# A change to a kernel

A Trainium2 kernel in raw Bass. Each change is traced through the code before it is run; then its result is given, and at the end why.

## The inputs

From the reference program:

~~~python
kernel_name = 'mk_early_fusion_d1_tok_img1024_r4_9fe0ab'
~~~

The reference program's inputs, by name, type and shape:

~~~text
x: float32 [64, 3, 224, 224]
txt: float32 [64, 32, 256]
L0_tok_W_embed: float32 [768, 256]
L0_tok_b_embed: float32 [256]
L0_tok_pos_embed: float32 [1, 196, 256]
L0_attn_Wq: float32 [256, 256]
L0_attn_Wk: float32 [256, 256]
L0_attn_Wv: float32 [256, 256]
L0_attn_Wo: float32 [256, 256]
L0_attn_bo: float32 [256]
L0_ffn_w_up: float32 [1024, 256]
L0_ffn_w_down: float32 [256, 1024]
~~~

## The kernel

This version passes the check below. Parts that the changes do not touch are left out, as marked.

~~~python
from contextlib import ExitStack
import numpy as np
import concourse.bass as bass
from concourse import mybir
ALU = mybir.AluOpType
ACT = mybir.ActivationFunctionType
AX = mybir.AxisListType
F32 = mybir.dt.float32
F32R = mybir.dt.float32r
F16 = mybir.dt.float16
BF16 = mybir.dt.bfloat16
B, C, SIDE, PATCH = 64, 3, 224, 16
NS = SIDE // PATCH
NPATCH = NS * NS
TXT = 32
S = NPATCH + TXT
R = S // 2
RP1 = NPATCH - R
D, H, HD, FF = 256, 16, 16, 1024
NPAIR = B // 2
T2 = 2 * S
TP = 2 * NPATCH
PROWS = 2 * C * NS
PCOLS = PATCH * SIDE
NFF = FF // 128
NXG = [(0, 5), (5, 10), (10, 14)]
VW = 2 * HD
Q4 = 4
SW = S + R
# ... lines 30 to 36 stand in the diff
PER = {"pix": 6, "emb": 2, "up": 8, "o": 2, "ht": 2, "xt": 2, "qk": 4, "v": 2, "ss": 1,
       "dn": 2, "x2t": 2, "mt": 2}
LAG = {"pix": 0, "emb": 0, "ht": 0, "xt": 0, "qk": 0, "v": 1, "o": 3, "x2t": 3, "up": 3,
       "ss": 3, "dn": 3}
MTLAG = (1, 2)
def lag(name, k):
    return MTLAG[k] if name == "mt" else LAG[name]
NDENSE = len(DENSE)
assert NDENSE % 3 == 0
def build(nc, x, txt, w_embed, b_embed, pos, wqkvo, bo, w_upT, w_downT, out):
    with ExitStack() as ctx:
# ... lines 48 to 55 left out
        posb = sb("posb", [R, 2, D], F32)
        borow = sb("borow", [R, D], F32)
        we = [sb("we_hi", [128, 6, D], F32R), sb("we_lo", [128, 6, D], F32R)]
        wa = [sb("wa_hi", [128, 4, 2, D], F32R), sb("wa_lo", [128, 4, 2, D], F32R)]
        wup = sb("wup", [128, 2, FF], BF16)
        wdn = sb("wdn", [128, NFF, D], BF16)
        tern = sb("tern", [128, 8], F32)
        pix = sb("pix", [PROWS, PCOLS], F32)
        pT = [sb("pT_hi", [128, 2, 2 * C * NPATCH], F32R), sb("pT_lo", [128, 2, 2 * C * NPATCH], F32R)]
        hT = sb("hT", [128, 2, TP], F32)
        h = sb("h", [128, 4, 4 * D], F32)
        st1 = sb("st1", [R, 4, 6], F32)
        mv1 = sb("mv1", [R, 4, 2], F32)
        rstd1 = sb("rstd1", [R, 4], F32)
        ve1 = sb("ve1", [R, 4], F32)
        exps = sb("exps", [R, 2, 4], F32)
        aT = [sb("aT_hi", [128, 2, T2], F32R), sb("aT_lo", [128, 2, T2], F32R)]
        ct = [sb("ct_hi", [128, 2, T2], F32R), sb("ct_lo", [128, 2, T2], F32R)]
# ... lines 74 to 86 left out
        rs = sb("rs", [128, 2, S], F32)
        cx = sb("cx", [128, 2, T2], F32)
        raw = sb("raw", [128, 2, 2, S], F32)
        xn = sb("xn", [R, 4 * D], F32)
        st2 = sb("st2", [R, 4, 6], F32)
        mv2 = sb("mv2", [R, 4, 2], F32)
        nb1 = sb("nb1", [R, 4], F32)
# ... lines 94 to 108 left out
        brow = xn[:, 0:D]
        dense = ctx.enter_context(nc.psum_tensor("dense", [128, 3, 512], F32))
        score = ctx.enter_context(nc.psum_tensor("score", [128, 4, 512], F32))
        pvps = ctx.enter_context(nc.psum_tensor("pvps", [128, 512], F32))
# ... lines 113 to 116 left out
        pe = {n: sem("pe_" + n) for n in ["pix", "emb", "ht", "xt", "qk", "v", "s", "st", "pv", "mt",
                                          "o", "x2t", "up", "ss", "dn", "init"]}
        a = {n: sem("a_" + n) for n in ["ro", "pix", "emb", "xt", "q", "v0", "exp", "mt", "raw",
                                        "ct", "x2t", "gelu", "sq", "w", "xn", "xn2"]}
        v = {n: sem("v_" + n) for n in ["pix", "h", "st1", "mv1", "nb", "ve1", "ve2", "rm2", "sc2", "rms", "cx", "xt", "km",
                                        "max", "m0", "mr", "m1", "m2", "rs", "ones", "ct", "h2", "st2",
                                        "mv2", "nb2", "x2t", "gl", "accl", "ss", "fin", "w"]}
        p = {n: sem("p_" + n) for n in ["mask", "gl", "bo", "rstd1", "pw2", "acc", "ss", "w"]}
        def began(pair):
            return not isinstance(pair, int) or pair >= 0
        def count(per, pair, k):
            return (min(pair, NPAIR - 1) if isinstance(pair, int) else pair) * per + k
        def apart(eng):
            eng.sem_inc(s_apart, 1)
        released = {"pix": v["pix"], "emb": a["emb"], "ht": v["h"], "xt": v["xt"],
                    "v": a["v0"], "o": v["h2"], "x2t": v["x2t"], "up": a["gelu"],
                    "ss": v["ss"], "dn": v["fin"], "mt": a["mt"]}
        def live(pair):
            return not isinstance(pair, int) or 0 <= pair < NPAIR
        def emptied(pair, name, k):
            m, back = DENSE.index((name, k)) - 3, 0
            while back < 3:
                if m < 0:
                    m, back = m + NDENSE, back + 1
                other, j = DENSE[m]
                if other != "spare":
                    before = pair + (lag(name, k) - back - lag(other, j))
                    if live(before):
                        if other == "qk":
                            return (v["km"] if j % 2 else a["q"]), count(2, before, j // 2 + 1)
                        return released[other], count(PER[other], before, j + 1)
                m -= 3
            return a["w"], 1
# ... lines 150 to 164 left out
        def bank_of(name, k):
            return dense[:, DENSE.index((name, k)) % 3]
        def hi_view(ap2d):
            return ap2d.bitcast(BF16)[:, 1::2]
        def col(blk, b):
            return b * S + blk * R
# ... lines 171 to 180 left out
        def _(sp):
            for i, (dst, src) in enumerate([
# ... lines 183 to 187 left out
                sp.dma_start(dst, src).then_inc(s_w, 16)
            xp = x.rearrange("b c (n q) w -> (b c n) (q w)", q=PATCH)
            def load_pixels(pair):
                sp.dma_start(pix[:], xp[bass.ds(pair * PROWS, PROWS), :]).then_inc(s_pix, 16)
            load_pixels(0)
            def store_result(pair, hs, blk):
                if live(pair):
                    sp.wait_ge(v["fin"], count(2, pair, blk + 1))
                    sp.dma_start(out[bass.ds(pair * 2, 2), blk * R:blk * R + R].rearrange("b r d -> r b d"),
                                 h[0:R, hs, 2 * D * blk:2 * D * blk + 2 * D].rearrange(
                                     "p (b d) -> p b d", b=2)).then_inc(s_out, 16)
            def repack(pair, k):
# ... lines 200 to 202 left out
                if k >= 2:
                    sp.wait_ge(v["cx"], count(4, pair, k - 1))
                    apart(sp)
                elif began(pair - 1):
                    sp.wait_ge(v["ct"], count(2, pair - 1, 2))
                    apart(sp)
                for y in range(2):
                    half = slice(64 * y, 64 * y + 64)
                    sp.dma_start(rs[half, k % 2], raw[1:128:2, k % 2, y]).then_inc(s_cx[k % 2], 16)
                    sp.dma_start(cx[half, c, b * S:b * S + S], raw[0:128:2, k % 2, y]).then_inc(s_cx[k % 2], 16)
            def step(t, hs):
# ... lines 214 to 216 left out
                if live(t):
# ... lines 218 to 220 left out
                    if began(t - 4):
                        sp.wait_ge(s_out, count(32, t - 4, 32))
                    sp.dma_start(h[RP1:R, hs, 2 * D:4 * D].rearrange("p (b d) -> p b d", b=2),
# ... lines 224 to 228 left out
                store_result(t - 3, (hs + 1) % 4, 0)
                store_result(t - 3, (hs + 1) % 4, 1)
# ... lines 231 to 235 left out
        def _(eng):
            def mm(*args, **kw):
                return nc.tensor.matmul(*args, **kw)
            def three(ps, stat, mov, start, stop):
                mm(ps, stat[0], mov[0], start=start, stop=False)
                mm(ps, stat[0], mov[1], start=False, stop=False)
                return mm(ps, stat[1], mov[0], start=False, stop=stop)
# ... lines 243 to 246 left out
            def pixels(pair, k):
                eng.wait_ge(*emptied(pair, "pix", k))
                ps = bank_of("pix", k)
# ... lines 250 to 252 left out
                for i, n in enumerate(range(n0, n1)):
                    last = nc.tensor.transpose(ps[:, i * PROWS:(i + 1) * PROWS],
                                               patches[:, ph, n], ident[0:PROWS, 0:PROWS])
                last.then_inc(pe["pix"], 1)
            def embed(pair, m, ph):
                if ph == 0:
                    eng.wait_ge(*emptied(pair, "emb", m))
                eng.wait_ge(v["pix"], count(6, pair, 3 * ph + 3))
                o = bank_of("emb", m)[:, 0:TP].rearrange("p (b n) -> p b n", b=2)
                for c in range(C):
                    mov = [q[:, ph].rearrange("p (b c n) -> p b c n", b=2, c=C)[:, :, c] for q in pT]
                    stat = [w[:, 2 * c + ph, m * 128:m * 128 + 128] for w in we]
                    last = three(o, stat, mov, ph == 0 and c == 0, ph == 1 and c == 2)
                if ph == 1:
                    last.then_inc(pe["emb"], 1)
            def hidden_rows(pair, blk):
                eng.wait_ge(*emptied(pair, "ht", blk))
                ps = bank_of("ht", blk)
# ... lines 271 to 273 left out
                for b in range(2):
                    for m in range(2):
                        c0 = b * NPATCH + blk * R
                        last = nc.tensor.transpose(ps[0:w, b * D + m * 128:b * D + m * 128 + 128],
                                                   hT[:, m, c0:c0 + w], ident[:])
                last.then_inc(pe["ht"], 1)
            def to_columns(pair, name, m, src):
                eng.wait_ge(*emptied(pair, name, m))
                ps = bank_of(name, m)
                for blk in range(2):
                    for b in range(2):
                        c0 = (2 * blk + b) * D + m * 128
                        last = nc.tensor.transpose(ps[:, col(blk, b):col(blk, b) + R], src[:, c0:c0 + 128],
                                                   ident[0:R, 0:R])
                last.then_inc(pe[name], 1)
            def queries_keys(pair, k):
                eng.wait_ge(*emptied(pair, "qk", k))
                ps = bank_of("qk", k)
                if k == 0:
                    eng.wait_ge(v["xt"], count(2, pair, 2))
                for c in range(2):
# ... lines 295 to 310 stand in the diff
                if m == 0:
                    eng.wait_ge(v["x2t"], count(2, pair, 2))
                for c in range(2):
                    for i in range(2):
                        last = mm(ps[:, 0:T2], wup[:, c, m * 128:m * 128 + 128], xT2[i][:, c],
                                  start=(c == 0 and i == 0), stop=(c == 1 and i == 1))
                last.then_inc(pe["up"], 1)
            def sum_squares(pair):
                eng.wait_ge(*emptied(pair, "ss", 0))
                ps = bank_of("ss", 0)
                eng.wait_ge(v["accl"], count(1, pair, 1))
                for j in range(4):
                    c0 = col(j // 2, j % 2)
                    mm(ps[0:R, j:j + 1], hi_view(acc[:, c0:c0 + R]), onesb[:, 0:1], start=True, stop=False)
                    last = mm(ps[0:R, j:j + 1], accl[:, c0:c0 + R], onesb[:, 0:1], start=False, stop=True)
                last.then_inc(pe["ss"], 1)
            def down(pair, blk, part):
                if part == 0:
                    eng.wait_ge(*emptied(pair, "dn", blk))
                    if blk == 0:
                        eng.wait_ge(v["gl"], count(5, pair, 5))
                        eng.wait_ge(p["gl"], count(3, pair, 3))
                b = part // 2
                c0 = col(blk, b)
                ps = bank_of("dn", blk)[0:R, b * D:b * D + D]
                for m in range(4 * (part % 2), 4 * (part % 2) + 4):
                    mm(ps, hi_view(g[:, m, c0:c0 + R]), wdn[:, m], start=(m == 0), stop=False)
                    last = mm(ps, gl[:, m, c0:c0 + R], wdn[:, m], start=False, stop=(m == NFF - 1))
                if part == 3:
                    last.then_inc(pe["dn"], 1)
            def quad(i):
                return slice(32 * i, 32 * i + 32)
            def scores_columns(t, u, k):
# ... lines 344 to 349 left out
                if r == 0:
                    eng.wait_ge(a["mt"], count(2, pair, b + 1))
# ... lines 352 to 355 left out
                for kb in range(2):
                    c0 = b * S + kb * R
                    for i in range(4):
                        last = mm(score[0:R, i, kb * S:S + kb * R], km[quad(i), buf, m, par, c0:c0 + R],
                                  qs[quad(i), buf, m, c0:b * S + S], start=False, stop=True,
                                  skip_group_check=True)
                last.then_inc(pe["st"], 1)
            def scores_rows(t, u, k):
# ... lines 364 to 369 left out
                for qb in range(2):
                    for i in range(4):
                        mm(score[0:R, i, qb * R:qb * S + R], qs[quad(i), 1 - u, m, b * S + qb * R:b * S + qb * R + R],
                           km[quad(i), 1 - u, m, par, b * S:b * S + R + qb * R], start=True, stop=False,
                           skip_group_check=True)
                for i in range(4):
                    o = score[0:R, i, 0:SW].rearrange("p (x w) -> p x w", w=R)[:, 0:3:2]
                    last = mm(o, identb[0:R, 0:R], cmask[0:R].rearrange("p (o w) -> p o w", o=1).broadcast_to([R, 2, R]),
                              start=False, stop=True, skip_group_check=True)
                last.then_inc(pe["s"], 1)
            def weighted_values(pair, par, gi):
# ... lines 381 to 386 left out
                elif gi == 0 and began(pair - 1):
# ... lines 388 to 390 left out
                for kb in range(2):
                    for i in range(4):
                        last = mm(pvps[quad(i), half * S + kb * R:half * S + S],
                                  vp[:, par, 2 * kb + b, 8 * (r // 2) + 2 * i + half],
                                  P_[:, i, kb * S:S + kb * R], start=(kb == 0), stop=(kb == 1),
                                  skip_group_check=True)
                last.then_inc(pe["pv"], 1)
            def maxima_rows(pair, b):
                eng.wait_ge(v["m2"], count(2, pair, b + 1))
                eng.wait_ge(*emptied(pair, "mt", b))
                for qb in range(2):
                    last = nc.tensor.transpose(bank_of("mt", b)[:, 0:256].bitcast(BF16)[:, qb * R:qb * R + R],
                                               mp[:, b, qb].rearrange("p i c -> p (i c)"), identb[0:R, 0:R])
                last.then_inc(pe["mt"], 1)
            def step(t, hs):
                u = hs % 2
                A, Bm, Cc, Dd = live(t), live(t - 1), live(t - 2), live(t - 3)
# ... lines 408 to 421 stand in the diff
                        pixels(t, 5)
                    if A and k == 2:
                        embed(t, 0, 1)
                    if Dd and k == 2:
                        eng.wait_ge(a["xn2"], count(4, t - 3, 4))
                        to_columns(t - 3, "x2t", 0, xn)
                        to_columns(t - 3, "x2t", 1, xn)
                    if Dd and k == 3:
                        for m in range(3, 8):
                            up(t - 3, m)
                    if A and k == 4:
# ... lines 433 to 439 stand in the diff
                    if Dd and k == 6:
# ... lines 441 to 455 stand in the diff
                    pair, gi = (t - 2, k + 2) if k < 6 else (t - 1, k - 6)
                    if live(pair):
                        weighted_values(pair, u if k < 6 else 1 - u, gi)
                    if A and k == 0:
# ... lines 460 to 465 stand in the diff
                        up(t - 3, 0)
                        up(t - 3, 1)
                        up(t - 3, 2)
                    if A and k == 3:
                        embed(t, 1, 0)
                        embed(t, 1, 1)
                    if Bm and k == 4:
                        maxima_rows(t - 1, 0)
                    if Dd and k == 4:
                        down(t - 3, 0, 0)
# ... lines 476 to 481 stand in the diff
            act = nc.scalar.activation
            gf = g[:].rearrange("p a b -> p (a b)")
            eng.wait_ge(s_w, 16 * 7)
            act(we[0][:].rearrange("p a b -> p (a b)"), gf[:, 0:1536], ACT.Copy).then_inc(a["w"], 1)
            act(wa[0][:].rearrange("p a b c -> p (a b c)"), gf[:, 1536:3584], ACT.Copy).then_inc(a["w"], 1)
            def reorder(pair, ph):
                if ph == 0:
                    eng.wait_ge(s_pix, count(16, pair, 16))
                    if began(pair - 4):
# ... lines 491 to 493 left out
                    if began(pair - 1):
                        eng.wait_ge(pe["pix"], count(6, pair - 1, 6))
                half = PCOLS // 2
                act(patches[:, ph].rearrange("p n (q w) -> p q n w", q=8),
                    pix[:, ph * half:ph * half + half].rearrange("p (q n w) -> p q n w", q=8, n=NS),
                    ACT.Copy).then_inc(a["ro"], 1)
            def pixels_hi(pair, k):
                n0, n1 = NXG[k % 3]
                eng.wait_ge(pe["pix"], count(6, pair, k + 1))
                if k == 0:
                    if began(pair - 1):
                        eng.wait_ge(pe["emb"], count(2, pair - 1, 2))
                src = bank_of("pix", k)[:, 0:(n1 - n0) * PROWS].rearrange("p (n r) -> p r n", r=PROWS)
                dst = pT[0][:, k // 3].rearrange("p (r n) -> p r n", n=NS)[:, :, n0:n1]
                act(dst, src, ACT.Copy).then_inc(a["pix"], 1)
            def hi_part(name, m, dst, pair):
                eng.wait_ge(pe[name], count(2, pair, m + 1))
                act(dst[:, m], bank_of(name, m)[:, 0:T2], ACT.Copy).then_inc(a[name], 1)
            def exponential(t, k):
# ... lines 513 to 517 left out
                elif began(pair - 1):
# ... lines 519 to 522 left out
            def gelu(pair, m):
                eng.wait_ge(pe["up"], count(8, pair, m + 1))
                if m == 0:
                    if began(pair - 1):
                        eng.wait_ge(pe["dn"], count(2, pair - 1, 2))
                act(g[:, m], bank_of("up", m)[:, 0:T2], ACT.Gelu).then_inc(a["gelu"], 1)
            def square(pair, m):
# ... lines 530 to 532 left out
                elif m == 0 and began(pair - 1):
                    eng.wait_ge(p["acc"], count(7, pair - 1, 7))
                act(sq[:, m % 4], g[:, m], ACT.Square).then_inc(a["sq"], 1)
            def queries(pair, u, m):
                eng.wait_ge(pe["qk"], count(4, pair, 2 * m + 1))
                if began(pair - 2):
                    eng.wait_ge(pe["st"], count(8, pair - 2, 8))
                act(qs[:, u, m], bank_of("qk", 2 * m)[:, 0:T2], ACT.Copy).then_inc(a["q"], 1)
            def value_rows(pair, u, blk):
                eng.wait_ge(pe["v"], count(2, pair, blk + 1))
                if blk == 0 and began(pair - 2):
                    eng.wait_ge(pe["pv"], count(8, pair - 2, 8))
                dst = vp[:, u, 2 * blk:2 * blk + 2].rearrange("p b e c -> p (b e) c")[:, :, 0:VW:2]
                act(dst, bank_of("v", blk)[0:R, 0:2 * D].rearrange("p (e c) -> p e c", c=HD),
                    ACT.Copy).then_inc(a["v0"], 1)
            def normalized(src, dst, scale, bias, s_out_, s_bias, pair):
                eng.wait_ge(s_bias, count(1, pair, 1))
                for j in range(4):
                    act(dst[:, j * D:j * D + D], src[:, j * D:j * D + D], ACT.Identity,
                        bias=bias[:, j:j + 1], scale=scale[:, j:j + 1]).then_inc(s_out_, 1)
            def maxima(pair, b):
                eng.wait_ge(pe["mt"], count(2, pair, b + 1))
                if began(pair - 1):
                    eng.wait_ge(pe["st"], count(8, pair - 1, 4 * b + 4))
# ... lines 557 to 562 stand in the diff
                    eng.wait_ge(s_cx[k % 2], count(128, pair, 64))
                elif began(pair - 1):
                    eng.wait_ge(s_cx[k % 2], count(128, pair - 1, 128))
                act(raw[:, k % 2].rearrange("p y s -> p (y s)"), pvps[:, 0:T2], ACT.Copy).then_inc(a["raw"], 1)
            def hidden_columns(pair, m):
                eng.wait_ge(pe["emb"], count(2, pair, m + 1))
                if m == 0 and began(pair - 1):
                    eng.wait_ge(pe["ht"], count(2, pair - 1, 2))
                act(hT[:, m], bank_of("emb", m)[:, 0:TP], ACT.Copy).then_inc(a["emb"], 1)
            reorder(0, 0)
            reorder(0, 1)
            def step(t, hs):
                u = hs % 2
# ... lines 576 to 583 stand in the diff
                        pixels_hi(t, 3)
                        pixels_hi(t, 4)
                        pixels_hi(t, 5)
                    if A and k == 2:
                        hidden_columns(t, 0)
                    if Dd and k == 2:
                        if began(t - 4):
                            eng.wait_ge(pe["up"], count(8, t - 4, 8))
                        hi_part("x2t", 0, xT2[0], t - 3)
                        hi_part("x2t", 1, xT2[0], t - 3)
                    if Dd and k == 3:
                        for m in range(8):
                            gelu(t - 3, m)
                            if 3 <= m < 7:
                                square(t - 3, m - 3)
                    if A and k == 4:
# ... lines 600 to 622 stand in the diff
                        eng.wait_ge(pe["xt"], count(2, t - 1, 2))
                        normalized(h[0:R, (hs + 1) % 4], xn, sc2[:], nb2, a["xn2"], v["nb2"], t - 3)
                    if Dd and k == 3:
                        square(t - 3, 4)
# ... lines 627 to 632 stand in the diff
                    if A and k == 6:
                        if began(t - 1):
# ... lines 635 to 642 stand in the diff
                        unscaled(pair, gi // 2)
                    if following and k in (6, 7):
                        reorder(t + 1, k - 6)
            steps(step, eng)
        @block.vector
        def _(eng):
            tt, ts = nc.vector.tensor_tensor, nc.vector.tensor_scalar
# ... lines 650 to 671 left out
            ts(tern[:, 2:4], dense[:, 0, 0:2], 0.5 / (D * FF), None, ALU.mult).then_inc(v["w"], 1)
            ts(tern[:, 4:6], dense[:, 0, 0:2], -0.5 / (D * FF), None, ALU.mult).then_inc(v["w"], 1)
            eng.wait_ge(v["w"], 5)
            for i, (src, dst) in enumerate(((hf, wup[:].rearrange("p a b -> p (a b)")),
                                            (h2f, wdn[:].rearrange("p a b -> p (a b)")))):
                below = gf[:, 0:2048]
                if i == 0:
                    eng.wait_ge(a["w"], 2)
                    tt(we[1][:].rearrange("p a b -> p (a b)"), gf[:, 0:1536],
                       we[0][:].bitcast(F32).rearrange("p a b -> p (a b)"), ALU.subtract).then_inc(v["w"], 1)
                    tt(wa[1][:].rearrange("p a b c -> p (a b c)"), gf[:, 1536:3584],
                       wa[0][:].bitcast(F32).rearrange("p a b c -> p (a b c)"), ALU.subtract).then_inc(v["w"], 1)
# ... lines 684 to 686 left out
                ts(below, src, tern[:, 4 + i:5 + i], None, ALU.is_lt).then_inc(v["w"], 1)
# ... lines 688 to 691 left out
                nc.vector.scalar_tensor_tensor(out=dst, in0=src, scalar=tern[:, 2 + i:3 + i], in1=below,
                                               op0=ALU.is_gt, op1=ALU.subtract).then_inc(v["w"], 1)
            tt(posb[:], posb[:], brow.rearrange("p (o d) -> p o d", o=1).broadcast_to([R, 2, D]),
               ALU.add).then_inc(v["w"], 1)
            eng.wait_ge(v["w"], 12)
            def pixels_lo(pair, k):
                n0, n1 = NXG[k % 3]
                eng.wait_ge(a["pix"], count(6, pair, k + 1))
                src = bank_of("pix", k)[:, 0:(n1 - n0) * PROWS].rearrange("p (n r) -> p r n", r=PROWS)
                hi, lo = [q[:, k // 3].rearrange("p (r n) -> p r n", n=NS)[:, :, n0:n1] for q in
                          (pT[0][:].bitcast(F32), pT[1])]
                tt(lo, src, hi, ALU.subtract).then_inc(v["pix"], 1)
            def lo_part(name, m, hi, lo, pair):
                eng.wait_ge(a[name], count(2, pair, m + 1))
                tt(lo[:, m], bank_of(name, m)[:, 0:T2], hi[:, m], ALU.subtract).then_inc(v[name], 1)
            def collect(pair, k):
                b, c = divmod(k, 2)
                eng.wait_ge(s_cx[k % 2], count(128, pair, 64 * (k // 2) + 64))
                nc.vector.reciprocal(rs[:, k % 2], rs[:, k % 2]).then_inc(v["rs"], 1)
# ... lines 711 to 719 stand in the diff
                    if began(pair - 1):
                        eng.wait_ge(pe["dn"], count(2, pair - 1, 2))
                tt(gl[:, m], g[:, m], hi_view(g[:, m]), ALU.subtract).then_inc(v["gl"], 1)
            def residual(pair, hs, blk):
                eng.wait_ge(pe["o"], count(2, pair, blk + 1))
                if blk == 0:
                    eng.wait_ge(p["bo"], count(4, pair, 4))
                w = slice(2 * D * blk, 2 * D * blk + 2 * D)
                tt(h[0:R, hs, w], bank_of("o", blk)[0:R, 0:2 * D], h[0:R, hs, w], ALU.add).then_inc(v["h2"], 1)
            def moments(src, st, mv, s_st, s_mv, pair):
                for j in range(4):
                    eng.bn_stats(st[:, j], src[:, j * D:j * D + D]).then_inc(s_st, 1)
# ... lines 732 to 735 left out
            def maxima_unit(pair, k):
                b, r = divmod(k, 4)
                eng.wait_ge(pe["s"], count(8, pair, k + 1))
                if k % 4 == 0 and began(pair - 1):
# ... lines 740 to 743 left out
            def maxima_parts(pair, b):
                eng.wait_ge(v["max"], count(8, pair, 4 * b + 4))
                if began(pair - 1):
                    eng.wait_ge(pe["mt"], count(2, pair - 1, b + 1))
                part = [mp[:, b].rearrange("p q i c -> p (q i) c")[:, :, 4 * i:4 * i + 4] for i in range(3)]
                top, rest = [z[:, b].rearrange("p q i r -> p (q i) r") for z in (mx, mr)]
                ts(part[0], top, -1.0, None, ALU.mult).then_inc(v["m0"], 1)
                eng.wait_ge(v["m0"], count(2, pair, b + 1))
                nc.vector.scalar_tensor_tensor(out=rest, in0=top, scalar=-1.0, in1=part[0],
                                               op0=ALU.mult, op1=ALU.subtract).then_inc(v["mr"], 1)
                eng.wait_ge(v["mr"], count(2, pair, b + 1))
                nc.vector.tensor_copy(part[1], rest).then_inc(v["m1"], 1)
                eng.wait_ge(v["m1"], count(2, pair, b + 1))
                tt(part[2], rest, part[1], ALU.subtract).then_inc(v["m2"], 1)
            def hidden(pair, hs, blk):
                eng.wait_ge(pe["ht"], count(2, pair, blk + 1))
                if blk == 0:
                    if began(pair - 4):
                        eng.wait_ge(s_out, count(32, pair - 4, 32))
                w = R if blk == 0 else RP1
                tt(h[0:w, hs, 2 * D * blk:2 * D * blk + 2 * D].rearrange("p (b d) -> p b d", b=2),
                   bank_of("ht", blk)[0:w].rearrange("p (b d) -> p b d", b=2),
                   posb[0:w, blk].rearrange("p (o d) -> p o d", o=1).broadcast_to([w, 2, D]),
                   ALU.add).then_inc(v["h"], 1)
            def keys(pair, u, m):
                eng.wait_ge(pe["qk"], count(4, pair, 2 * m + 2))
                if began(pair - 2):
                    eng.wait_ge(pe["st"], count(8, pair - 2, 8))
                for par in range(2):
                    last = ts(km[:, u, m, par], bank_of("qk", 2 * m + 1)[:, 0:T2], pmask[:, par:par + 1], None,
                              ALU.mult)
                last.then_inc(v["km"], 1)
            def bias_of(mv, rstd, nb, s_nb):
                nc.vector.scalar_tensor_tensor(out=nb[:], in0=mv[:, :, 0:1].rearrange("p j o -> p (j o)"),
                                               scalar=-1.0, in1=rstd, op0=ALU.mult,
                                               op1=ALU.mult).then_inc(s_nb, 1)
            def scale_of(pair):
                eng.wait_ge(p["pw2"], count(1, pair, 1))
                tt(rm2[:, 0], pw2[:, 0], pw2[:, 1], ALU.mult).then_inc(v["rm2"], 1)
# ... lines 783 to 787 left out
                if began(pair - 1):
                    eng.wait_ge(a["xn2"], count(4, pair - 1, 4))
                tt(sc2[:], pw2[:, 0], rm2[:, 2], ALU.mult).then_inc(v["sc2"], 1)
# ... lines 791 to 798 left out
            def final(pair, hs, blk):
# ... lines 800 to 802 left out
                for b in range(2):
                    w = slice((2 * blk + b) * D, (2 * blk + b + 1) * D)
                    last = nc.vector.scalar_tensor_tensor(
                        out=h[0:R, hs, w], in0=bank_of("dn", blk)[0:R, b * D:b * D + D],
                        scalar=ssq[:, 2, 2 * blk + b:2 * blk + b + 1], in1=h[0:R, hs, w],
                        op0=ALU.mult, op1=ALU.add)
                last.then_inc(v["fin"], 1)
            def step(t, hs):
                u = hs % 2
                A, Bm, Cc, Dd = live(t), live(t - 1), live(t - 2), live(t - 3)
# ... lines 813 to 820 stand in the diff
                        eng.wait_ge(v["h2"], count(2, t - 3, 2))
                        if began(t - 4):
                            eng.wait_ge(v["nb2"], count(1, t - 4, 1))
                        moments(h[0:R, (hs + 1) % 4], st2, mv2, v["st2"], v["mv2"], t - 3)
                        eng.wait_ge(v["mv2"], count(4, t - 3, 4))
                        if began(t - 4):
                            eng.wait_ge(p["pw2"], count(1, t - 4, 1))
# ... lines 828 to 830 left out
                    if A and k == 0:
# ... lines 832 to 834 left out
                    if A and k == 1:
                        pixels_lo(t, 3)
                        pixels_lo(t, 4)
                        pixels_lo(t, 5)
                    if Dd and k == 1:
                        scale_of(t - 3)
                    if Cc and k == 1:
                        collect(t - 2, 0)
# ... lines 843 to 858 stand in the diff
                        if began(t - 1):
                            eng.wait_ge(v["nb"], count(1, t - 1, 1))
                        moments(h[0:R, hs], st1, mv1, v["st1"], v["mv1"], t)
                        eng.wait_ge(v["mv1"], count(4, t, 4))
                        if began(t - 1):
                            eng.wait_ge(p["rstd1"], count(1, t - 1, 1))
                        ts(ve1[:], mv1[:, :, 1:2].rearrange("p j o -> p (j o)"), EPS, None,
                           ALU.add).then_inc(v["ve1"], 1)
                    if A and k == 5:
                        eng.wait_ge(p["rstd1"], count(1, t, 1))
                        if began(t - 1):
                            eng.wait_ge(a["xn"], count(4, t - 1, 4))
                        bias_of(mv1, rstd1[:], nb1, v["nb"])
                    if Dd and k == 5:
                        eng.wait_ge(p["acc"], count(7, t - 3, 7))
                        if began(t - 4):
                            eng.wait_ge(pe["ss"], count(1, t - 4, 1))
                        tt(accl[:], acc[:], hi_view(acc[:]), ALU.subtract).then_inc(v["accl"], 1)
                    if Dd and k == 6:
                        eng.wait_ge(pe["ss"], count(1, t - 3, 1))
                        if began(t - 4):
                            eng.wait_ge(p["ss"], count(1, t - 4, 1))
                        ts(ssq[:, 0], bank_of("ss", 0)[0:R, 0:4], 1.0 / FF, None, ALU.mult).then_inc(v["ss"], 1)
                        final(t - 3, (hs + 1) % 4, 0)
                        final(t - 3, (hs + 1) % 4, 1)
# ... lines 884 to 900 stand in the diff
            tt, ts = nc.gpsimd.tensor_tensor, nc.gpsimd.tensor_scalar
            for idn in (ident, identb):
                eng.memset(idn[:], 0.0).then_inc(p["w"], 1)
            eng.memset(cmask[:], 0.0).then_inc(p["w"], 1)
            eng.wait_ge(p["w"], 3)
            for idn in (ident, identb):
                nc.gpsimd.affine_select(out=idn[:], in_=idn[:], compare_op=ALU.not_equal, fill=1.0, base=0,
# ... lines 908 to 911 left out
            def causal(pair, gi):
                eng.wait_ge(a["exp"], count(8, pair, gi + 1))
                apart(eng)
                for c0 in (0, S):
# ... lines 916 to 918 left out
            def gelu_lo(pair, m):
                eng.wait_ge(a["gelu"], count(8, pair, m + 1))
                if m == 0:
                    if began(pair - 1):
                        eng.wait_ge(pe["dn"], count(2, pair - 1, 2))
                tt(gl[:, m], g[:, m], hi_view(g[:, m]), ALU.subtract).then_inc(p["gl"], 1)
            def accumulate(pair, m):
                eng.wait_ge(a["sq"], count(8, pair, m + 1))
                if m == 1:
                    if began(pair - 1):
                        eng.wait_ge(pe["ss"], count(1, pair - 1, 1))
                    if began(pair - 1):
# ... lines 931 to 933 left out
                tt(acc[:], sq[:, 0] if m == 1 else acc[:], sq[:, m % 4], ALU.add).then_inc(p["acc"], 1)
            def step(t, hs):
                A, Dd = live(t), live(t - 3)
                for k in range(8):
                    if Dd and k == 1:
                        eng.wait_ge(v["ve2"], count(1, t - 3, 1))
                        if began(t - 4):
                            eng.wait_ge(v["sc2"], count(1, t - 4, 1))
                        tt(pw2[:], ve2[:], exps[:], ALU.pow).then_inc(p["pw2"], 1)
                    if Dd and k == 3:
                        gelu_lo(t - 3, 0)
                        gelu_lo(t - 3, 2)
                        gelu_lo(t - 3, 4)
                        accumulate(t - 3, 1)
                        accumulate(t - 3, 2)
                    if Dd and k == 4:
                        accumulate(t - 3, 4)
                        accumulate(t - 3, 5)
                    if Dd and k == 6:
                        eng.wait_ge(v["ss"], count(1, t - 3, 1))
                        if began(t - 4):
                            eng.wait_ge(v["rms"], count(2, t - 4, 2))
                        tt(ssq[:, 1], ssq[:, 0], exps[:, 1], ALU.pow).then_inc(p["ss"], 1)
# ... lines 957 to 959 left out
                    if Dd and k == 3:
                        accumulate(t - 3, 3)
                    if A and k == 4:
                        eng.wait_ge(v["ve1"], count(1, t, 1))
                        if began(t - 1):
                            eng.wait_ge(a["xn"], count(4, t - 1, 4))
                        tt(rstd1[:], ve1[:], exps[:, 0], ALU.pow).then_inc(p["rstd1"], 1)
                    if Dd and k == 4:
                        accumulate(t - 3, 6)
                        accumulate(t - 3, 7)
                    if A and k in (6, 7):
                        if k == 6:
                            eng.wait_ge(a["xn"], count(4, t, 4))
                        for j in (2 * k - 12, 2 * k - 11):
                            tt(h[0:R, hs, j * D:j * D + D], h[0:R, hs, j * D:j * D + D], borow[:],
                               ALU.add).then_inc(p["bo"], 1)
            steps(step, eng)
def kernel(x, txt, L0_tok_W_embed, L0_tok_b_embed, L0_tok_pos_embed, L0_attn_Wq, L0_attn_Wk,
# ... lines 978 to 982 left out
    we = np.asarray(L0_tok_W_embed).reshape(6, 128, D).transpose(1, 0, 2).reshape(128, 6 * D)
    wq, wk, wv, wo = (np.asarray(z).T for z in (L0_attn_Wq, L0_attn_Wk, L0_attn_Wv, L0_attn_Wo))
    wo = wo.reshape(2, 4, 2, HD, D).transpose(0, 2, 1, 3, 4).reshape(D, D)
    wqkvo = np.stack([wq, wk, wv, wo]).reshape(4, 2, 128, D)
    wqkvo = wqkvo.transpose(2, 0, 1, 3).reshape(128, 8 * D)
    w_upT = np.asarray(L0_ffn_w_up).T.reshape(2, 128, FF).transpose(1, 0, 2).reshape(128, 2 * FF)
    w_downT = np.asarray(L0_ffn_w_down).T.reshape(NFF, 128, D).transpose(1, 0, 2).reshape(128, NFF * D)
    pos = np.asarray(L0_tok_pos_embed)[0]
    pos = np.concatenate([pos, pos[:TXT]]).reshape(2, R, D).transpose(1, 0, 2)
    arrays = {
        "x": contiguous(np.asarray(x)), "txt": contiguous(np.asarray(txt)), "w_embed": contiguous(we),
        "b_embed": contiguous(np.broadcast_to(np.asarray(L0_tok_b_embed), (R, D))),
        "pos": contiguous(pos), "wqkvo": contiguous(wqkvo),
        "bo": contiguous(np.broadcast_to(np.asarray(L0_attn_bo), (R, D))),
# ... lines 997 to 1001 left out
    out = nc.dram_tensor("out", (B, S, D), F32, kind="ExternalOutput").ap()
# ... lines 1003 to 1005 left out
~~~

## The check

Each version is built for the chip and then run in the instruction-level simulator with its race detector on. The run must end, and the outputs must be finite and agree with the reference within bounds. A version can fail by a data race, a semaphore race, a deadlock, NaN or inf, wrong values, a read of memory that it has not written, or a refusal by the build. The simulator fills memory that was never written with NaN and refuses most reads of bytes that still belong to an earlier tile. The race detector takes semaphore waits and drains, with what follows from them, as order. Queue order serves between TensorE's matmuls and transposes, except in the row-tile case below; on another engine it does not order a compute instruction's write after an earlier compute instruction's read, whatever the distance. It also counts as data races, when nothing orders them, two engines on one PSUM bank and 32-partition quadrant, reads included; two matmuls from different row tiles of one tiling mode into one bank and quadrant; and two Pool instructions in which different Q7 cores both read or both write the same 16 partitions, the cores being counted from each operand's start partition. A wait on an engine's compute instruction covers its earlier compute instructions. Most reads of SBUF or PSUM bytes last written under another tensor's name are refused, padding included.

## Change 1, to the kernel above

~~~diff
--- before.py
+++ after.py
@@ -30,7 +30,7 @@
 EPS = 1e-5
 RMS_EPS = 1e-8
 NEG = -1e30
-DENSE = [("mt", 1), ("o", 0), ("o", 1), ("pix", 0), ("pix", 1), ("pix", 2), ("v", 0), ("pix", 3), ("pix", 4),
+DENSE = [("o", 0), ("o", 1), ("pix", 0), ("pix", 1), ("pix", 2), ("mt", 1), ("v", 0), ("pix", 3), ("pix", 4),
          ("pix", 5), ("emb", 0), ("x2t", 0), ("x2t", 1), ("up", 0), ("up", 1), ("up", 2), ("up", 3), ("up", 4),
          ("up", 5), ("up", 6), ("up", 7), ("emb", 1), ("ht", 0), ("ht", 1), ("v", 1), ("mt", 0), ("dn", 0),
          ("dn", 1), ("ss", 0), ("xt", 0), ("xt", 1), ("qk", 0), ("qk", 1), ("qk", 2), ("qk", 3), ("spare", 0)]
@@ -295,16 +295,26 @@
                     last = three(ps[:, 0:T2], [w[:, k % 2, c, (k // 2) * 128:(k // 2) * 128 + 128] for w in wa],
                                  [q[:, c] for q in aT], c == 0, c == 1)
                 last.then_inc(pe["qk"], 1)
-            def token_product(pair, name, blk, wi):
-                eng.wait_ge(*emptied(pair, name, blk))
-                ps = bank_of(name, blk)
-                src = aT if name == "v" else ct
+            def values(pair, blk):
+                eng.wait_ge(*emptied(pair, "v", blk))
                 for b in range(2):
                     for c in range(2):
-                        last = three(ps[0:R, b * D:b * D + D],
-                                     [q[:, c, col(blk, b):col(blk, b) + R] for q in src],
-                                     [w[:, wi, c] for w in wa], c == 0, c == 1)
-                last.then_inc(pe[name], 1)
+                        last = three(bank_of("v", blk)[0:R, b * D:b * D + D],
+                                     [q[:, c, col(blk, b):col(blk, b) + R] for q in aT],
+                                     [w[:, 2, c] for w in wa], c == 0, c == 1)
+                last.then_inc(pe["v"], 1)
+            def projection(pair):
+                for b in range(2):
+                    eng.wait_ge(v["ct"], count(2, pair, b + 1))
+                    for blk in range(2):
+                        if b == 0:
+                            eng.wait_ge(*emptied(pair, "o", blk))
+                        for c in range(2):
+                            last = three(bank_of("o", blk)[0:R, b * D:b * D + D],
+                                         [q[:, c, col(blk, b):col(blk, b) + R] for q in ct],
+                                         [w[:, 3, c] for w in wa], c == 0, c == 1)
+                        if b == 1:
+                            last.then_inc(pe["o"], 1)
             def up(pair, m):
                 eng.wait_ge(*emptied(pair, "up", m))
                 ps = bank_of("up", m)
@@ -408,14 +418,10 @@
                 for k in range(8):
                     if Bm:
                         scores_rows(t, u, k)
-                    if Cc and k == 0:
-                        maxima_rows(t - 2, 1)
                     if Dd and k == 0:
-                        eng.wait_ge(v["ct"], count(2, t - 3, 2))
-                        token_product(t - 3, "o", 0, 3)
-                        token_product(t - 3, "o", 1, 3)
+                        projection(t - 3)
                     if Bm and k == 1:
-                        token_product(t - 1, "v", 0, 2)
+                        values(t - 1, 0)
                     if A and k == 1:
                         pixels(t, 3)
                         pixels(t, 4)
@@ -433,7 +439,7 @@
                         hidden_rows(t, 0)
                         hidden_rows(t, 1)
                     if Bm and k == 4:
-                        token_product(t - 1, "v", 1, 2)
+                        values(t - 1, 1)
                     if Dd and k == 5:
                         down(t - 3, 0, 1)
                         down(t - 3, 0, 2)
@@ -441,15 +447,10 @@
                         sum_squares(t - 3)
                         down(t - 3, 1, 1)
                         down(t - 3, 1, 2)
-                        down(t - 3, 1, 3)
                     if A and k == 7:
                         queries_keys(t, 0)
                         queries_keys(t, 1)
                     scores_columns(t, u, k)
-                    if A and k == 6:
-                        eng.wait_ge(a["xn"], count(4, t, 4))
-                        to_columns(t, "xt", 0, xn)
-                        to_columns(t, "xt", 1, xn)
                     if A and k == 7:
                         queries_keys(t, 2)
                         queries_keys(t, 3)
@@ -460,6 +461,8 @@
                         pixels(t, 0)
                         pixels(t, 1)
                         pixels(t, 2)
+                    if Cc and k == 0:
+                        maxima_rows(t - 2, 1)
                     if A and k == 1:
                         embed(t, 0, 0)
                     if Dd and k == 2:
@@ -476,6 +479,12 @@
                     if Dd and k == 5:
                         down(t - 3, 0, 3)
                         down(t - 3, 1, 0)
+                    if Dd and k == 6:
+                        down(t - 3, 1, 3)
+                    if A and k == 6:
+                        eng.wait_ge(a["xn"], count(4, t, 4))
+                        to_columns(t, "xt", 0, xn)
+                        to_columns(t, "xt", 1, xn)
             steps(step, eng)
         @block.scalar
         def _(eng):
@@ -557,6 +566,12 @@
                 ps = bank_of("mt", b)[:, 0:256].bitcast(BF16)
                 act(mT[:, b, 0:S], ps[:, 0:S], ACT.Copy)
                 act(mT[:, b, S:SW], ps[:, R:S], ACT.Copy).then_inc(a["mt"], 1)
+            def context_hi(pair, b):
+                if b == 0 and began(pair - 1):
+                    eng.wait_ge(pe["o"], count(2, pair - 1, 2))
+                eng.wait_ge(v["cx"], count(4, pair, 2 * b + 2))
+                w = slice(b * S, b * S + S)
+                act(ct[0][:, :, w], cx[:, :, w], ACT.Copy).then_inc(a["ct"], 1)
             def unscaled(pair, k):
                 eng.wait_ge(pe["pv"], count(8, pair, 2 * k + 2))
                 if k >= 2:
@@ -576,8 +591,6 @@
                 A, Bm, Cc, Dd = live(t), live(t - 1), live(t - 2), live(t - 3)
                 following = A and (not isinstance(t, int) or t + 1 < NPAIR)
                 for k in range(8):
-                    if Cc and k == 0:
-                        maxima(t - 2, 1)
                     if Bm and k == 1:
                         value_rows(t - 1, 1 - u, 0)
                     if A and k == 1:
@@ -600,23 +613,15 @@
                         hidden_columns(t, 1)
                     if Bm and k == 4:
                         value_rows(t - 1, 1 - u, 1)
-                    if Cc and k == 7:
-                        if began(t - 3):
-                            eng.wait_ge(pe["o"], count(2, t - 3, 2))
-                        eng.wait_ge(v["cx"], count(4, t - 2, 4))
-                        for c in range(2):
-                            act(ct[0][:, c], cx[:, c], ACT.Copy).then_inc(a["ct"], 1)
-                    if A and k == 5:
-                        if began(t - 1):
-                            eng.wait_ge(pe["xt"], count(2, t - 1, 2))
-                        if began(t - 3):
-                            eng.wait_ge(pe["x2t"], count(2, t - 3, 2))
-                        normalized(h[0:R, hs], xn, rstd1[:], nb1, a["xn"], v["nb"], t)
+                    if A and k == 7:
+                        queries(t, u, 0)
                     exponential(t, k)
                     if A and k == 0:
                         pixels_hi(t, 0)
                         pixels_hi(t, 1)
                         pixels_hi(t, 2)
+                    if Cc and k == 0:
+                        maxima(t - 2, 1)
                     if Dd and k == 1:
                         if began(t - 4):
                             eng.wait_ge(pe["x2t"], count(2, t - 4, 2))
@@ -627,6 +632,8 @@
                         square(t - 3, 5)
                     if Bm and k == 4:
                         maxima(t - 1, 0)
+                    if Cc and k == 4:
+                        context_hi(t - 2, 0)
                     if Dd and k == 4:
                         square(t - 3, 6)
                         square(t - 3, 7)
@@ -635,8 +642,15 @@
                             eng.wait_ge(pe["v"], count(2, t - 1, 2))
                         hi_part("xt", 0, aT[0], t)
                         hi_part("xt", 1, aT[0], t)
+                    if Cc and k == 7:
+                        context_hi(t - 2, 1)
+                    if A and k == 5:
+                        if began(t - 1):
+                            eng.wait_ge(pe["xt"], count(2, t - 1, 2))
+                        if began(t - 3):
+                            eng.wait_ge(pe["x2t"], count(2, t - 3, 2))
+                        normalized(h[0:R, hs], xn, rstd1[:], nb1, a["xn"], v["nb"], t)
                     if A and k == 7:
-                        queries(t, u, 0)
                         queries(t, u, 1)
                     pair, gi = (t - 2, k + 2) if k < 6 else (t - 1, k - 6)
                     if live(pair) and gi % 2 == 1:
@@ -711,9 +725,10 @@
                 eng.wait_ge(v["rs"], count(4, pair, k + 1))
                 w = slice(b * S, b * S + S)
                 tt(cx[:, c, w], cx[:, c, w], rs[:, k % 2], ALU.mult).then_inc(v["cx"], 1)
-            def context_lo(pair, c):
-                eng.wait_ge(a["ct"], count(2, pair, c + 1))
-                tt(ct[1][:, c], cx[:, c], ct[0][:, c].bitcast(F32), ALU.subtract).then_inc(v["ct"], 1)
+            def context_lo(pair, b):
+                eng.wait_ge(a["ct"], count(2, pair, b + 1))
+                w = slice(b * S, b * S + S)
+                tt(ct[1][:, :, w], cx[:, :, w], ct[0][:, :, w].bitcast(F32), ALU.subtract).then_inc(v["ct"], 1)
             def gelu_lo(pair, m):
                 eng.wait_ge(a["gelu"], count(8, pair, m + 1))
                 if m == 1:
@@ -813,8 +828,8 @@
                 for k in range(8):
                     if Bm:
                         maxima_unit(t - 1, k)
-                    if Bm and k in (3, 7):
-                        maxima_parts(t - 1, k // 4)
+                    if Bm and k == 3:
+                        maxima_parts(t - 1, 0)
                     if Dd and k == 0:
                         residual(t - 3, (hs + 1) % 4, 0)
                         residual(t - 3, (hs + 1) % 4, 1)
@@ -843,16 +858,12 @@
                     if Dd and k == 2:
                         lo_part("x2t", 0, xT2[0], xT2[1], t - 3)
                         lo_part("x2t", 1, xT2[0], xT2[1], t - 3)
-                    if Dd and k == 3:
-                        gelu_lo(t - 3, 1)
-                        gelu_lo(t - 3, 3)
-                    if Dd and k == 4:
-                        gelu_lo(t - 3, 5)
-                        gelu_lo(t - 3, 6)
-                        gelu_lo(t - 3, 7)
                     if A and k == 4:
                         hidden(t, hs, 0)
                         hidden(t, hs, 1)
+                    if Dd and k == 4:
+                        gelu_lo(t - 3, 6)
+                        gelu_lo(t - 3, 7)
                     if A and k == 4:
                         eng.wait_ge(v["h"], count(2, t, 2))
                         eng.wait_ge(s_txt, count(16, t, 16))
@@ -884,17 +895,23 @@
                     if A and k == 6:
                         lo_part("xt", 0, aT[0][:].bitcast(F32), aT[1], t)
                         lo_part("xt", 1, aT[0][:].bitcast(F32), aT[1], t)
+                    if Dd and k == 3:
+                        gelu_lo(t - 3, 1)
+                        gelu_lo(t - 3, 3)
+                        gelu_lo(t - 3, 5)
                     if Cc and k in (3, 5):
                         collect(t - 2, k // 2)
-                    if Cc and k == 6:
-                        collect(t - 2, 3)
+                    if Cc and k == 5:
+                        context_lo(t - 2, 0)
                     if A and k == 7:
                         keys(t, u, 0)
                     if Cc and k == 7:
-                        context_lo(t - 2, 0)
+                        collect(t - 2, 3)
                         context_lo(t - 2, 1)
                     if A and k == 7:
                         keys(t, u, 1)
+                    if Bm and k == 7:
+                        maxima_parts(t - 1, 1)
             steps(step, eng)
         @block.gpsimd
         def _(eng):
~~~

### Trace

1. The hunks in order.
   - DENSE: `("mt",1)` goes from index 0 to index 5. o0, o1, pix0, pix1, pix2 move down by one, so their banks change.
   - TensorE: `token_product` becomes `values` and `projection`. `projection` waits on `v["ct"]` per batch.
   - TensorE step: `maxima_rows(t-2,1)` goes after the pixels at k=0. `down(1,3)` and the xt transposes go to the tail of k=6.
   - ScalarE: new `context_hi(pair,b)`. `maxima(t-2,1)` and `normalized` go after `exponential`, and `queries(…,0)` goes before it.
   - VectorE: `context_lo` is cut by batch. `gelu_lo`, `collect(3)` and `maxima_parts(…,1)` move later.

2. Bank table. The new indices are o0 0, o1 1, pix0 2, pix1 3, pix2 4, mt1 5, v0 6, pix3 7, pix4 8, pix5 9, emb0 10, and from there as before up to spare 35. There are still 36 entries. TensorE issue order in step t is: projection (o0, o1), pixels 0–2, mt1, then at k=1 v0 and pixels 3–5. This equals the table order, which `emptied` relies on.

3. Does each moved entry wait for the true last user of its bank, in a middle step?
   - o0: -3→33, qk2, so `a["q"]` 2 of t-1. o1: 34, qk3, so `v["km"]` 2.
   - pix0: 35 is spare, then 32, qk1, so `v["km"]` 1.
   - pix1: o0, `v["h2"]` of t-3, 1. pix2: o1, 2.
   - mt1: pix0, before = t-2+2 = t, so `v["pix"]` 1.
   - v0: pix1, `v["pix"]` 2. pix3: pix2. pix4: mt1, before = t-2, so `a["mt"]` 2.

   Every one names the final reader of that bank.

4. The ends of the loop.
   - t=2, mt1 of pair 0: pix0 of pair 2 is live.
   - t=33, mt1 of pair 31: pix0 of 33, qk1 of 32 and xt0 of 32 are not live, then dn0 of t-4=29 gives `v["fin"]`. No bank 2 user follows dn0 of 29 before this one.
   - t=32, v0 of 31: pix1 is not live, o0 of 29 gives `v["h2"]`, written at this step's k=0.
   - t=34, o0 of 31: 33 and 30 are not live, then dn1 of pair 30.

5. Is `projection` right in PSUM? For b=0 it fills bank 0 columns 0:256, then bank 1 columns 0:256. For b=1 it fills columns 256:512 of each. The Trainium skill's PSUM page says a start clears the bank's written bits and not its data. Each b=0 group has ended before the b=1 start, so nothing later accumulates onto it. `pe["o"]` rises only at b=1, once per block, and `residual` reads block 0 after 1, when both halves are complete.

6. Context split: does each half hold finished data? `collect` k gives b,c=divmod(k,2), so after k=0,1 batch 0 is complete and `v["cx"]` is 2. `context_hi(0)` waits 2*0+2=2, and `context_hi(1)` waits 4. `context_lo(b)` waits `a["ct"]` b+1, which carries the `v["cx"]` wait with it. TensorE waits `v["ct"]` b+1 and reads only columns b*S+blk*R, inside that half. Shapes are [128,2,228] on both sides.

7. Overwrites of ct and cx. `context_hi(pair,0)` waits `pe["o"]` 2 of pair-1, and that projection waited `v["ct"]` 2, so both TensorE and the VectorE reader of ct[0] are done. The b=1 call follows on the same queue after that wait. `context_lo` inherits it by `a["ct"]`. cx is rewritten by repack k=0 after `v["ct"]` 2 of pair-1. Within a pair, repack 2 may write batch 1 columns [228,456) while `context_hi(0)` reads [0,228) and [456,684), which is disjoint.

8. Is there a cycle at k=7?
   - TensorE: qk0, qk1, score columns, qk2, qk3, weighted values. qk3 (index 34) waits index 31, `a["q"]` 1.
   - ScalarE: `queries(0)` first, needing only qk0, then `exponential(7)`, then `context_hi(1)`, needing `v["cx"]` 4.
   - VectorE: `keys(0)` needs qk1, then `collect(3)` needs raw 4 repacked. That raw came from `unscaled(t-2,3)` at k=5. Then `context_lo(1)`, `keys(1)`, `maxima_parts`.

   Each wait points to something already issuable. No cycle.

9. k=6. xt0 (index 29) waits dn0, `v["fin"]` 1, and xt1 waits dn1, `v["fin"]` 2. `final(1)` needs `down(1,3)`, which stands before the xt transposes in the new tail. `down(1,3)` stands behind weighted values of (t-1,0), which lean on k=5 work in ScalarE and Pool. VectorE's `maxima_unit(6)` is ahead of `final`, so score columns are not blocked by it. The dn1 group in bank 0 stays open over score, pvps and bank 1 work only, so no start clears it.

10. k=3 to k=5. `gelu_lo` order stays 1,3,5,6,7, so `v["gl"]` 5 still means all of them, and m=1 still comes first with the `pe["dn"]` wait. `gelu_lo(6)` now follows `hidden`, whose transposes TensorE issues at the head of k=4, ahead of `down(0,0)`. `context_hi(0)` at k=4 waits `collect(1)` at k=3, behind gelu 6, which ScalarE issued at its own k=3 head. Squares 6 and 7 follow it, and Pool and accl need them only later.

11. Maxima. `maxima_parts(t-1,1)` at the end of k=7 feeds `maxima_rows` at the next k=0. Weighted values run unit k+2 of t-2. `maxima_rows(…,0)` comes at the tail of k=4, so score columns run one unit ahead of that, and batch 1 starts at k=1. `maxima(t-2,1)` comes at the end of k=0, in time. The mx reuse wait is in lines left out, but VectorE's next batch 1 write is only at k=4.

12. `normalized` for xn keeps the waits on `pe["xt"]` of t-1 and `pe["x2t"]` of t-3. Its nb comes from VectorE at k=5 and needs only Pool at k=4, and `unscaled(3)` comes after it without a loop back. `queries(0)` keeps its `pe["st"]` wait, met at k=4.

13. Weighing: no fault was found. The riskiest new access is `context_hi(pair,0)` writing ct[0] while an older projection could still read it. It is closed by `eng.wait_ge(pe["o"], count(2, pair - 1, 2))`. What risk remains lies in waits not printed. The forecast is that the version passes.

Verdict before the run: it passes the check (chance of passing: 88 in 100).

### Result

The version passed the check.

## Why change 1 passed

A near version deadlocked:

~~~text
DeadlockException: Deadlock detected!
simulate(): machine quiescent with 54 timeline(s) still parked — deadlock:
  core 0 I-10704: parked on SemWait { wait: SyncWait { sync_type: semaphore, id: 124, ant_name: Some("a_pix"), wait_mode: sem_ge_imm, wait_value: Some(13), wait_reg: None }, receive_overhead_ns: 7 }
  core 0 I-1249: parked on SemWait { wait: SyncWait { sync_type: semaphore, id: 139, ant_name: Some("v_pix"), wait_mode: sem_ge_imm, wait_value: Some(13), wait_reg: None }, receive_overhead_ns: 29 }
[cut]
~~~

From that version to this one:

~~~diff
--- before.py
+++ after.py
@@ -617,10 +617,10 @@
                         queries(t, u, 0)
                     exponential(t, k)
-                    if Cc and k == 0:
-                        maxima(t - 2, 1)
                     if A and k == 0:
                         pixels_hi(t, 0)
                         pixels_hi(t, 1)
                         pixels_hi(t, 2)
+                    if Cc and k == 0:
+                        maxima(t - 2, 1)
                     if Dd and k == 1:
                         if began(t - 4):
~~~

The most fragile place is `("mt", 1)` in its new slot, index 5 of `DENSE`. By the code, `emptied(t - 2, "mt", 1)` goes back three entries to `("pix", 0)`. The lags give pair t, so `maxima_rows(t - 2, 1)` waits for `v["pix"]` at 6t + 1.

That count comes from `pixels_lo(t, 0)`, which waits for `a["pix"]` at 6t + 1, raised by `pixels_hi(t, 0)` on ScalarE. ScalarE must therefore issue `pixels_hi(t, 0)` before `maxima(t - 2, 1)`, which waits for `pe["mt"]` from those same `maxima_rows`. The passing version does so. TensorE likewise issues `pixels(t, 0)` before `maxima_rows(t - 2, 1)`.

The near version differs only in that ScalarE order. At t = 2 both targets are 6·2 + 1 = 13, and the message shows `a_pix` and `v_pix` parked at 13. Likely I-10704 is the VectorE wait in `pixels_lo(2, 0)` and I-1249 the TensorE wait in `maxima_rows(0, 1)`. ScalarE's own wait is not in the printed part, but the code closes the cycle: ScalarE, TensorE, VectorE, ScalarE.

Before the change `("mt", 1)` had index 0, and its wait led to `a["q"]` of pair t - 1. `maxima(t - 2, 1)` could then stand at the head of k = 0.

On a chip. No chip run of this version is shown, and a pass in the simulator leaves that open.

The trace in hindsight. The forecast was right, but the deciding order was not traced. Step 3 found that mt1 waits for `v["pix"]` 1 of pair t. Steps 8 and 11 never joined that to ScalarE's order at k = 0; step 11 only says "in time". The result settles that this order runs.

Step 1 is false in that all of `gelu_lo` moves later: `gelu_lo(t - 3, 5)` moves earlier, from k = 4 to k = 3. Step 8 is false in "needing only qk0": `queries` also waits for `pe["st"]` at 8 of pair t - 2, as step 12 says. Step 10's "behind gelu 6" holds only as a count: at k = 3 `collect(t - 2, 1)` stands behind `gelu_lo` 1, 3 and 5, the last of which waits for `a["gelu"]` at 6; `gelu_lo` 6 is at k = 4. Step 12's "needs only Pool at k=4" leaves out that `bias_of` also stands behind `eng.wait_ge(a["xn"], count(4, t - 1, 4))`, though Pool makes the same wait before it writes `rstd1`, so this adds nothing new.

Steps 9, 11 and 12 rest in part on left-out lines for the units of `exponential` and `scores_columns`.

To carry over. When an entry moves in a rotating PSUM bank table, recompute which release its wait now names, then check that every engine on the path to that release issues its part before it waits on the moved entry's result.
